# A change to a kernel

A Trainium2 kernel in raw Bass. Each change is traced through the code before it is run; then its result is given, and at the end why.

## The inputs

From the reference program:

~~~python
kernel_name = 'mk_conv_preact_d4_conv_nhwc384_d2d9ba'
~~~

The reference program's inputs, by name, type and shape:

~~~text
x: float32 [8, 8, 11, 384]
L0_conv_knowledge_mask: complex64 [8, 11, 384, 384]
L0_conv_polarization: float32 [8]
L0_conv_gauss_mean: float32 [8]
L0_conv_gauss_std: float32 [8]
L1_conv_knowledge_mask: complex64 [8, 11, 384, 384]
L1_conv_polarization: float32 [8]
L1_conv_gauss_mean: float32 [8]
L1_conv_gauss_std: float32 [8]
L2_conv_knowledge_mask: complex64 [8, 11, 384, 384]
L2_conv_polarization: float32 [8]
L2_conv_gauss_mean: float32 [8]
L2_conv_gauss_std: float32 [8]
L3_conv_knowledge_mask: complex64 [8, 11, 384, 384]
L3_conv_polarization: float32 [8]
L3_conv_gauss_mean: float32 [8]
L3_conv_gauss_std: float32 [8]
~~~

## The kernel

This version passes the check below. Parts that the changes do not touch are left out, as marked.

~~~python
import numpy as np
import concourse.bass as bass
import concourse.mybir as mybir
from contextlib import ExitStack
F32 = mybir.dt.float32
ALU = mybir.AluOpType
ACT = mybir.ActivationFunctionType
AX = mybir.AxisListType
B, N, C, S = 8, 8, 11, 384
LAYERS = 4
P = 128
BI = B * N
HALF = S // 2 + 1
REST = HALF - P
SCH = S // P
# ... lines 16 to 22 stand in the diff
TINY = 1e-17
GN_EPS = 1e-5
TWO_PI_HI = 6.28125
TWO_PI_LO = 2 * np.pi - 6.28125
ROUND = 12582912.0
COLS = {}
_at = 0
for _name, _n in (("ident", P), ("fold", P), ("samebatch", P), ("rows2", P), ("groupmean", BI),
                  ("pick16", 2 * B), ("spread8", P), ("onehot", N), ("rb", 2 * B), ("ones16", 2 * B)):
    COLS[_name] = (_at, _n)
    _at += _n
NCONST = _at
def constants():
# ... lines 36 to 39 left out
    ri, b, i = np.meshgrid(np.arange(2), np.arange(B), np.arange(N), indexing="ij")
    ri, b, i = ri.ravel(), b.ravel(), i.ravel()
    rb = np.repeat(np.arange(2), B), np.tile(np.arange(B), 2)
    put("ident", np.eye(P))
    put("fold", np.block([[np.eye(BI), -np.eye(BI)], [-np.eye(BI), np.eye(BI)]]))
    put("samebatch", (b[:BI, None] == b[None, :]) * 1.0)
    put("rows2", np.tile(np.eye(BI), (1, 2)))
    put("groupmean", (b[:BI, None] == b[None, :BI]) / (N * C * GE))
# ... lines 48 to 50 left out
    put("rb", np.eye(2 * B))
    put("ones16", np.ones((1, 2 * B)))
    s = np.arange(S)
    ang = 2 * np.pi * ((s[:, None] * s[None, :]) % S) / S
    dft = np.stack([np.cos(ang), -np.sin(ang)], 1).reshape(SCH, P, 2, S).transpose(1, 0, 2, 3)
    w = np.where((s == 0) | (s == S // 2), 1.0, 2.0)[:, None, None] / (S * N)
    inv = np.stack([np.cos(ang), -np.sin(ang)], 1) * w
    idft = np.zeros((P, 2, 2, S))
    idft[:, 0] = inv[:P]
    idft[P - REST:, 1] = inv[P:HALF]
    f = np.float32
    return (t.astype(f), np.ascontiguousarray(dft.reshape(P, -1)).astype(f),
            np.ascontiguousarray(idft.reshape(P, -1)).astype(f))
def smear_layers(nc, x, masks, pols, means, stds, const_d, dft_d, idft_d, out):
    ctx = ExitStack()
    with ctx:
        def sb(name, *shape):
            return ctx.enter_context(nc.sbuf_tensor(name, list(shape), F32))
        def ps(name, *shape):
            return ctx.enter_context(nc.psum_tensor(name, list(shape), F32))
        def sem(name):
            return ctx.enter_context(nc.semaphore(name))
        raw = sb("raw", P, RAW, SCH, 2 * S)
        squares = sb("squares", P, SCH, 2 * S)
        qsum = sb("qsum", P, SCH, S)
        wT = sb("wT", P, 4, SCH, S)
        expT = sb("expT", P, 2, SCH, S)
        kmax = sb("kmax", P, 4, SCH)
        negk = sb("negk", P, 4, SCH)
        zsum = sb("zsum", P, 4, SCH)
# ... lines 81 to 87 stand in the diff
        acc = sb("acc", P, 2, HALF)
        tmrow = sb("tmrow", 2 * B, N, HALF)
# ... lines 90 to 115 stand in the diff
        tiny2 = sb("tiny2", P, 1)
        gneps = sb("gneps", P, 1)
        pcol0 = sb("pcol0", N, 3, LAYERS)
        prow0 = sb("prow0", 1, 3, LAYERS, N)
        pcol = sb("pcol", P, 5, LAYERS)
        prow = sb("prow", 2 * B, 5, LAYERS, N)
        ptmp = sb("ptmp", P, 2, LAYERS * N)
        lcol = sb("lcol", P, 3)
        lrow = sb("lrow", 2 * B, 3, N)
        QT = ps("QT", P, SCH, 512)
        PA = ps("PA", P, 1024)
        PB = ps("PB", P, 1024)
        X = ps("X", P, 512)
        def con(name, rows):
            a, n = COLS[name]
            return cst[0:rows, a:a + n]
        ident = con("ident", P)
        SM = X[:, 0:HALF]
        TM = X[0:2 * B, SLOT:SLOT + HALF]
        raw_loaded = [sem(f"raw_loaded{k}") for k in range(RAW)]
        consts_loaded = sem("consts_loaded")
# ... lines 137 to 146 left out
        szT_ready = sem("szT_ready")
        szb_ready = sem("szb_ready")
        szrow_ready = sem("szrow_ready")
# ... lines 150 to 152 left out
        Et_ready = sem("Et_ready")
        smtm_ready = sem("smtm_ready")
        prod_ready = sem("prod_ready")
        tmrow_ready = sem("tmrow_ready")
        acc_done = sem("acc_done")
        Et_re_ready = sem("Et_re_ready")
# ... lines 159 to 168 left out
        centred_sq = sem("centred_sq")
        vtot_ready = sem("vtot_ready")
        var_psum = sem("var_psum")
        rstd_ready = sem("rstd_ready")
        dchot_ready = sem("dchot_ready")
        nb_psum = sem("nb_psum")
        corr_ready = sem("corr_ready")
        mix_exp = sem("mix_exp")
        mix_ready = sem("mix_ready")
        xn_ready = sem("xn_ready")
        xT_psum = sem("xT_psum")
        xT_ready = sem("xT_ready")
# ... lines 181 to 186 stand in the diff
        Yt_ready = sem("Yt_ready")
        y_psum = sem("y_psum")
        x_kept = sem("x_kept")
        pool_gate = sem("pool_gate")
        dve_gate = sem("dve_gate")
        x_final = sem("x_final")
        stored = sem("stored")
        class Tally:
            def __init__(self, per_layer, per_c):
                self.per_layer, self.per_c, self.n, self.base = per_layer, per_c, 0, 0
            def layer(self, l):
                if isinstance(self.base, int):
                    self.start = self.base + self.n
                self.base, self.n = l * (self.per_layer + C * self.per_c) + self.start, 0
            def channel(self, c):
                assert self.n == self.per_layer, (self.n, self.per_layer)
                self.base, self.n = self.base + self.per_layer + c * self.per_c, 0
            def end(self):
                assert self.n == self.per_c, (self.n, self.per_c)
# ... lines 206 to 212 stand in the diff
            return n + 1
        def wait(eng, s, value):
            if not isinstance(value, int) or value > 0:
                eng.wait_ge(s, value)
        def prologue(step):
            for g in range(-AHEAD, 0):
                step(0, g)
        block = ctx.enter_context(nc.Block())
        @block.sync
        def _(eng):
            def load(l, n, j, t):
                eng.dma_start(raw[:, j % RAW, :, :],
                              masks[l][j, n].rearrange("(m p) f -> p m f", p=P)).then_inc(raw_loaded[j % RAW], 16)
            for s in from_one:
# ... lines 227 to 233 stand in the diff
                for l in range(LAYERS):
                    eng.dma_start(pcol0[:, k, l:l + 1], par[l].rearrange("(i o) -> i o", o=1)).then_inc(consts_loaded, 16)
                    eng.dma_start(prow0[:, k, l, :], par[l].rearrange("(o i) -> o i", o=1)).then_inc(consts_loaded, 16)
            eng.dma_start(dft[:, :, :, :].rearrange("p a b s -> p (a b s)"), dft_d).then_inc(consts_loaded, 16)
            eng.dma_start(idft[:, :, :, :].rearrange("p a b s -> p (a b s)"), idft_d).then_inc(consts_loaded, 16)
            for j in range(4, RAW):
                load(0, 0, j, j)
            for l in range(LAYERS):
                with eng.Fori(1 if l == 0 else 0, C) as n:
                    it = n + l * C
                    for j in range(N):
                        eng.wait_ge(Et_ready, past((it - 1) * N + j + 1))
                        load(l, n, j, 0)
# ... lines 247 to 254 stand in the diff
        N_CONST_LOADS = 4 + 2 * 3 * LAYERS
        @block.scalar
        def _(eng):
            eng.preload_act_table_set("natural_log_exp_and_others")
            eng.wait_ge(consts_loaded, 16 * N_CONST_LOADS)
            eng.wait_ge(memset_done, 1)
            eng.wait_ge(trig_in, 1)
            eng.activation(pcol[:, 3:5, :], ptmp[:, 0:2, 0:LAYERS], ACT.Sin).then_inc(trig_out, 1)
            eng.wait_ge(trig_in, 2)
            eng.activation(prow[:, 3:5, :, :].rearrange("p a l i -> p a (l i)"), ptmp[0:2 * B, :, :],
                           ACT.Sin).then_inc(trig_out, 1)
            eng.preload_act_table_set("natural_log_exp_and_others")
            def take_squares(t, j):
                eng.wait_ge(raw_loaded[j % RAW], (t - (j % RAW)) * 2 + 16)
                wait(eng, qsum_ready, t)
                eng.activation(squares[:, :, :], raw[:, j % RAW, :, :], ACT.Square).then_inc(squares_ready, 1)
            def inverse_magnitude(t, j):
                eng.wait_ge(qT_ready, t + 1)
                wait(eng, Et_ready, past(t - 3))
                w = wT[:, j % 4, :, :]
                eng.activation(w, QT[:, :, 0:S], ACT.Ln, bias=tiny2[:, 0:1]).then_inc(ln_done, 1)
                eng.wait_ge(ln_done, t + 1)
                eng.activation(w, w, ACT.Exp, scale=-0.5).then_inc(rinv_ready, 1)
            def exponentials(t, j):
                eng.wait_ge(negk_ready, t + 1)
                for k in range(SCH):
# ... lines 281 to 305 stand in the diff
            prologue(step)
            with eng.Fori(0, LAYERS) as l:
                eng.wait_ge(mean_psum, l + 1)
                eng.activation(mean[:, :], PA[0:BI, 0:G], ACT.Copy).then_inc(mean_ready, 1)
# ... lines 310 to 316 stand in the diff
                eng.activation(rstd[:, :], rstd[:, :], ACT.Exp, scale=-0.5).then_inc(rstd_ready, 1)
                eng.wait_ge(corr_ready, l + 1)
                eng.activation(mixcol[:, :, :], mixcol[:, :, :], ACT.Square).then_inc(act_done, 1)
                eng.activation(mixrow[:, :, :, :], mixrow[:, :, :, :], ACT.Square).then_inc(act_done, 1)
# ... lines 321 to 335 stand in the diff
            def sum_squares(t):
                eng.wait_ge(squares_ready, t + 1)
                wait(eng, qT_ready, t)
                v = squares[:, :, :].rearrange("p m (t r) -> p m t r", r=2)
                eng.tensor_tensor(qsum[:, :, :], v[:, :, :, 0], v[:, :, :, 1], ALU.add).then_inc(qsum_ready, 1)
            def weights(t, j):
# ... lines 342 to 383 stand in the diff
                k = in_.shape[0]
                return eng.transpose(out, in_, cst[0:k, 0:k])
            eng.wait_ge(consts_loaded, 16 * N_CONST_LOADS)
            eng.matmul(PA[:, 0:3 * LAYERS], con("spread8", N), pcol0[:, :, :], start=True, stop=True)
            eng.matmul(PA[0:2 * B, 64:64 + 3 * LAYERS * N], con("ones16", 1), prow0[:, :, :, :],
                       start=True, stop=True).then_inc(params_ready, 1)
            def rows_of_sz(t):
                eng.wait_ge(szT_ready, t + 1)
                eng.wait_ge(Et_re_ready, t + 1)
                for u in range(2):
                    for k, n in ((0, P), (1, REST)):
                        last = turn(PA[:, u * HALF + k * P:u * HALF + k * P + n], szx[0:n, k, (1 - u) * BI:(3 - u) * BI])
                last.then_inc(szb_ready, 1)
            def transpose_squares(t):
                eng.wait_ge(qsum_ready, t + 1)
                wait(eng, kmax_done, t)
                for k in range(SCH):
                    for m in range(SCH):
                        last = turn(QT[:, k, m * P:(m + 1) * P], qsum[:, m, k * P:(k + 1) * P])
                last.then_inc(qT_ready, 1)
            def transpose_weights(t, j):
                eng.wait_ge(w_ready, t + 1)
                wait(eng, Et_ready, past(t))
                for m in range(SCH):
                    for k, n in ((0, P), (1, REST)):
                        last = turn(PB[:, m * SLOT + k * P:m * SLOT + k * P + n], wT[0:n, j % 4, k, m * P:(m + 1) * P])
                last.then_inc(wN_ready, 1)
            def transpose_raw(t, j, ri):
                if ri == 0:
                    wait(eng, szrow_ready, t)
                else:
                    eng.wait_ge(En_ready, t + 1)
                bank = (PA, PB)[ri]
                v = raw[:, j % RAW, :, :].rearrange("p m (t r) -> p m t r", r=2)
                for k in range(SCH):
                    for m, n in ((0, P), (1, REST)):
                        last = turn(bank[:, k * SLOT + m * P:k * SLOT + m * P + n], v[0:n, m, k * P:(k + 1) * P, ri])
                last.then_inc(rT_ready, 1)
            def products_sm(t, j):
                eng.wait_ge(En_ready, t + 1)
                wait(eng, prod_ready, past(t))
                wait(eng, tmrow_ready, past(t))
                for m in range(SCH):
                    for ri in range(2):
                        eng.matmul(SM, sig[:, m, (1 - ri) * BI:(3 - ri) * BI], En[:, j % 2, ri, m, :],
                                   start=(m == 0 and ri == 0), stop=(m == SCH - 1 and ri == 1))
            def products_tm(t, j):
# ... lines 431 to 447 stand in the diff
                if j + 1 >= 0:
# ... lines 449 to 459 stand in the diff
                    for ri in range(2):
                        for k in range(SCH):
# ... lines 462 to 473 stand in the diff
                eng.matmul(PB[0:BI, 0:G], con("groupmean", P), gtot[:, :], start=True, stop=True).then_inc(var_psum, 1)
                eng.wait_ge(dchot_ready, l + 1)
                eng.matmul(PA[:, 0:C * N], con("samebatch", BI), dchot[:, :, :], start=True, stop=True)
# ... lines 477 to 531 stand in the diff
                                                  (PA[0:2 * B, 64:64 + 3 * LAYERS * N],
                                                   prow[:, 0:3, :, :], 2 * B, LAYERS * N))):
                v = dst.rearrange("p a l -> p (a l)") if k == 0 else dst.rearrange("p a l i -> p (a l i)")
                ins = eng.tensor_copy(v, src)
                then(ins)
                pol, std = v[:, 0:w], v[:, 2 * w:3 * w]
                r, turns = ptmp[0:n, 0, 0:w], ptmp[0:n, 1, 0:w]
                then(eng.reciprocal(std, std))
                then(eng.tensor_scalar(turns, pol, 1 / (2 * np.pi), ROUND, ALU.mult, ALU.add))
                then(eng.tensor_scalar(turns, turns, ROUND, None, ALU.subtract))
                then(eng.scalar_tensor_tensor(r, turns, -TWO_PI_HI, pol, ALU.mult, ALU.add))
                then(eng.scalar_tensor_tensor(r, turns, -TWO_PI_LO, r, ALU.mult, ALU.add))
                then(eng.tensor_scalar(r, r, 3.1415925, -3.1415925, ALU.min, ALU.max))
                then(eng.tensor_scalar(turns, r, -1.0, None, ALU.mult))
                then(eng.tensor_tensor(turns, turns, r, ALU.max))
                then(eng.tensor_scalar(turns, turns, -1.0, np.pi / 2, ALU.mult, ALU.add))
                eng.tensor_scalar(turns, turns, 1.0, None, ALU.mult).then_inc(trig_in, 1)
                eng.wait_ge(trig_out, k + 1)
            eng.tensor_copy(zinv[:, 0:1], tiny2[:, :]).then_inc(params_read, 1)
            def magnitudes(t, j):
                eng.wait_ge(rinv_ready, t + 1)
                wait(eng, w_ready, t - 1)
                eng.sem_inc(dve_gate, 1)
                for k in range(SCH):
                    last = eng.tensor_tensor_reduce(expT[:, j % 2, k, :], QT[:, k, 0:S], wT[:, j % 4, k, :], 1.0, 0.0,
                                                    ALU.mult, ALU.max, kmax[:, j % 4, k:k + 1])
                last.then_inc(kmax_done, 1)
                eng.wait_ge(kmax_done, t + 1)
# ... lines 560 to 570 stand in the diff
                eng.wait_ge(wN_ready, t + 1)
                wait(eng, smtm_ready, past(t - 1))
                v = raw[:, j % RAW, :, :].rearrange("p m (t r) -> p m t r", r=2)
                eng.scalar_tensor_tensor(En[:, j % 2, 0, :, :], v[:, :, 0:HALF, 0], TINY, view(PB), ALU.add, ALU.mult)
                eng.tensor_tensor(En[:, j % 2, 1, :, :], v[:, :, 0:HALF, 1], view(PB), ALU.mult).then_inc(En_ready, 1)
            def mask_transposed(t, j, ri):
                eng.wait_ge(rT_ready, 2 * t + ri + 1)
                w = wT[:, j % 4, :, 0:HALF]
                if ri == 0:
                    eng.scalar_tensor_tensor(Et[:, j % 2, 0, :, :], view(PA), TINY, w, ALU.add, ALU.mult).then_inc(Et_re_ready, 1)
                else:
                    eng.tensor_tensor(Et[:, j % 2, 1, :, :], view(PB), w, ALU.mult).then_inc(Et_ready, 1)
            def products(t, j):
                eng.wait_ge(smtm_ready, past(t + 1))
                eng.wait_ge(szrow_ready, t + 1)
                wait(eng, acc_done, past(t))
# ... lines 587 to 596 stand in the diff
                if j + 3 >= 0:
# ... lines 598 to 627 stand in the diff
                    eng.wait_ge(centred_sq, PIECES * l + k + 1)
                    then(eng.tensor_reduce(vpart[:, k, :], v.rearrange("p c g e -> p g c e"), AX.XY, ALU.add))
                eng.tensor_reduce(gtot[0:BI, :], vpart[:, :, :].rearrange("p k g -> p g k"), AX.X, ALU.add).then_inc(vtot_ready, 1)
                eng.wait_ge(rstd_ready, l + 1)
                then(eng.scalar_tensor_tensor(gtmp[:, :, :], mean[:, :].unsqueeze(1).to_broadcast([BI, C, G]), -float(GE),
                                              gsum[:, :, :], ALU.mult, ALU.add))
                then(eng.tensor_tensor(gtmp[:, :, :], gtmp[:, :, :], rstd[:, :].unsqueeze(1).to_broadcast([BI, C, G]), ALU.mult))
                then(eng.tensor_reduce(dc[:, :], gtmp[:, :, :], AX.X, ALU.add))
                eng.tensor_tensor(dchot[:, :, :], dc[:, :].unsqueeze(2).to_broadcast([BI, C, N]),
                                  con("onehot", BI).unsqueeze(1).to_broadcast([BI, C, N]), ALU.mult).then_inc(dchot_ready, 1)
# ... lines 638 to 640 left out
                then(eng.tensor_copy(lrow[:, 2:3, :], prow[:, 3:4, l, :]))
                eng.wait_ge(nb_psum, l + 1)
                eng.tensor_copy(nb[:, :, :].rearrange("p c n -> p (c n)"), PA[:, 0:C * N])
                eng.tensor_copy(xi[:, :], PA[:, 96:96 + C])
                then(eng.tensor_copy(nb16[:, :, :].rearrange("p c n -> p (c n)"), PA[0:2 * B, 128:128 + C * N]))
                then(eng.tensor_tensor(mixcol[:, :, :], nb[:, :, :], xi[:, :].unsqueeze(2).to_broadcast([P, C, N]), ALU.mult))
                then(eng.tensor_scalar(mixcol[:, :, :], mixcol[:, :, :], 1.0 / S, lcol[:, 0:1], ALU.mult, ALU.subtract))
                eng.tensor_scalar(mixcol[:, :, :], mixcol[:, :, :], lcol[:, 1:2], None, ALU.mult)
                wait(eng, mixB_ready, past(l * C))
                then(eng.tensor_tensor(mixrow[:, :, :, :], nb16[:, :, :].unsqueeze(3).to_broadcast([2 * B, C, N, N]),
                                       nb16[:, :, :].unsqueeze(2).to_broadcast([2 * B, C, N, N]), ALU.mult))
                mr = mixrow[:, :, :, :].rearrange("p c j i -> p (c j) i")
                def row(k):
                    return lrow[:, k, :].unsqueeze(1).to_broadcast([2 * B, C * N, N])
                then(eng.scalar_tensor_tensor(mr, mr, 1.0 / S, row(0), ALU.mult, ALU.subtract))
                eng.tensor_tensor(mr, mr, row(1), ALU.mult).then_inc(corr_ready, 1)
                eng.wait_ge(act_done, 4 * l + 4)
                eng.wait_ge(mix_exp, l + 1)
                then(eng.tensor_reduce(keep[:, 0:C], mixcol[0:BI, :, :], AX.X, ALU.add))
                eng.tensor_scalar(keep[:, 0:C], keep[:, 0:C], -1.0 / N, 1.0, ALU.mult, ALU.add)
                eng.tensor_scalar(mixcol[:, :, :], mixcol[:, :, :], lcol[:, 2:3], None, ALU.mult)
                eng.tensor_tensor(mr, mr, row(2), ALU.mult).then_inc(mix_ready, 1)
                eng.wait_ge(mix_ready, l + 1)
                fetch(l * (C + 1), 0)
# ... lines 665 to 693 stand in the diff
    from concourse.bass_utils import run_bass_kernel_spmd as _run
    nc = _bacc.Bacc("TRN2", target_bir_lowering=False, num_devices=1)
    arrays = {}
    def give(name, a):
        arrays[name] = np.ascontiguousarray(a)
        return nc.dram_tensor(name, arrays[name].shape, F32, kind="ExternalInput").ap()
    x = give("x", inputs["x"])
    par = {k: [] for k in _PARAMS}
    for l in range(LAYERS):
# ... lines 703 to 708 left out
    out = nc.dram_tensor("out", (B, N, C, S), F32, kind="ExternalOutput").ap()
# ... lines 710 to 712 left out
~~~

## The check

Each version is built for the chip and then run in the instruction-level simulator with its race detector on. The run must end, and the outputs must be finite and agree with the reference within bounds. A version can fail by a data race, a semaphore race, a deadlock, NaN or inf, wrong values, a read of memory that it has not written, or a refusal by the build. The simulator fills memory that was never written with NaN and refuses most reads of bytes that still belong to an earlier tile.

## Change 1, to the kernel above

~~~diff
--- before.py
+++ after.py
@@ -16,7 +16,7 @@
 G, GE = 32, S // 32
 TILES = N * C * LAYERS
 RAW = 8
-PIECE = 3
+PIECE = 2
 PIECES = -(-C // PIECE)
 AHEAD = 4
 SLOT = 256
@@ -81,7 +81,7 @@
         zinv = sb("zinv", P, SCH)
         En = sb("En", P, 2, 2, SCH, HALF)
         Et = sb("Et", P, 2, 2, SCH, HALF)
-        szT = sb("szT", P, SCH, 3 * B)
+        szT = sb("szT", P, 2, SCH, 3 * B)
         szx = sb("szx", P, 2, 3 * BI)
         szrow = sb("szrow", P, 2, HALF)
         prod = sb("prod", P, 2, HALF)
@@ -90,26 +90,27 @@
         mixB = sb("mixB", 2 * B, N, P)
         mixrow = sb("mixrow", 2 * B, C, N, N)
         sig = sb("sig", P, SCH + 1, 3 * BI)
+        sigY = sb("sigY", P, 2, 3 * BI)
         signext = sb("signext", P, SCH + 1, 3 * BI)
         xT = sb("xT", P, SCH, BI)
-        xall = sb("xall", BI, C + 1, S)
+        xall = sb("xall", BI, C + 2, S)
         xn = sb("xn", P, S)
-        scr = sb("scr", BI, PIECE, S)
+        scr = sb("scr", P, PIECE, S)
         gsum = sb("gsum", BI, C, G)
-        gtmp = sb("gtmp", BI, C, G)
+        gtmp = scr[0:BI, 0, 0:C * G].rearrange("p (c g) -> p c g", g=G)
         gtot = sb("gtot", P, G)
         vpart = sb("vpart", BI, PIECES, G)
         mean = sb("mean", BI, G)
         rstd = sb("rstd", BI, G)
         dc = sb("dc", BI, C)
         dchot = sb("dchot", BI, C, N)
-        nb = sb("nb", P, C, N)
+        nb = scr[:, 1, 0:C * N].rearrange("p (c n) -> p c n", n=N)
         xi = sb("xi", P, C)
         nb16 = sb("nb16", 2 * B, C, N)
         mixcol = sb("mixcol", P, C, N)
         keep = sb("keep", BI, C + 1)
         Yt = sb("Yt", P, 2, P)
-        Ytmp = sb("Ytmp", P, 2, P)
+        Ytmp = scr[:, 0, 0:2 * P].rearrange("p (k q) -> p k q", k=2)
         cst = sb("cst", P, NCONST)
         dft = sb("dft", P, SCH, 2, S)
         idft = sb("idft", P, 2, 2, S)
@@ -181,6 +182,8 @@
         sig_psum = sem("sig_psum")
         signext_ready = sem("signext_ready")
         sig_ready = sem("sig_ready")
+        sigY_ready = sem("sigY_ready")
+        y_steps = sem("y_steps")
         mixB_ready = sem("mixB_ready")
         t1_psum = sem("t1_psum")
         ya_psum = sem("ya_psum")
@@ -206,7 +209,7 @@
             def next(self):
                 self.n += 1
                 return self.base + (self.n - 1)
-        from_one = (Et_ready, prod_ready, sig_psum, sig_ready, ya_psum, tmrow_ready,
+        from_one = (x_kept, szb_ready, y_psum, Et_ready, prod_ready, sig_psum, sig_ready, ya_psum, tmrow_ready,
                     smtm_ready, acc_done, xT_psum, mixB_ready, Yt_ready, t1_psum,
                     x_final)
         def past(n):
@@ -227,7 +230,7 @@
                 eng.sem_inc(s, 1)
             load(0, 0, 0, 0)
             eng.dma_start(cst[:, :], const_d).then_inc(consts_loaded, 16)
-            eng.dma_start(xall[:, 0:C, :], x.rearrange("b i c s -> (b i) c s")).then_inc(consts_loaded, 16)
+            eng.dma_start(xall[:, 1:C + 1, :], x.rearrange("b i c s -> (b i) c s")).then_inc(consts_loaded, 16)
             for j in range(1, 4):
                 load(0, 0, j, j)
             for k, par in enumerate((pols, means, stds)):
@@ -247,8 +250,8 @@
             for j in range(AHEAD):
                 eng.wait_ge(Et_ready, past(TILES - N + j + 1))
                 load(0, 0, j, 0)
-            eng.wait_ge(x_final, past(C * LAYERS))
-            eng.dma_start(out.rearrange("b i c s -> (b i) c s"), xall[:, 0:C, :]).then_inc(stored, 16)
+            eng.wait_ge(x_final, past((C + 1) * LAYERS))
+            eng.dma_start(out.rearrange("b i c s -> (b i) c s"), xall[:, 1:C + 1, :]).then_inc(stored, 16)
             eng.wait_ge(stored, 16)
             for j in range(AHEAD):
                 eng.wait_ge(raw_loaded[j], 16 * (TILES // RAW + 1))
@@ -281,25 +284,33 @@
                     a = expT[:, j % 2, k, :]
                     e = eng.activation(a, a, ACT.Exp, bias=negk[:, j % 4, k:k + 1], accum_out=zsum[:, j % 4, k:k + 1])
                 e.then_inc(exp_ready, 1)
+            def rows_of_sz(t, j, c):
+                eng.wait_ge(szb_ready, past(t + 1))
+                eng.wait_ge(prod_ready, past(t))
+                eng.activation(szrow[:, :, :], PA[:, 0:2 * HALF], ACT.Copy,
+                               scale=mixcol[:, c, j:j + 1]).then_inc(szrow_ready, 1)
             def step(base, j, c=None):
                 t = base + j
-                if c is not None:
-                    eng.wait_ge(szb_ready, t + 1)
-                    wait(eng, prod_ready, past(t))
-                    eng.activation(szrow[:, :, :], PA[:, 0:2 * HALF], ACT.Copy,
-                                   scale=mixcol[:, c, j:j + 1]).then_inc(szrow_ready, 1)
                 if j + 4 >= 0:
                     take_squares(t + 4, j + 4)
+                if c is not None:
+                    if j == 4:
+                        fetch_x(c[1])
+                    if j == 5:
+                        fetch_sig(c[1], c[2])
+                    rows_of_sz(t, j, c[0])
                 if j + 3 >= 0:
                     inverse_magnitude(t + 3, j + 3)
                 if j + 2 >= 0:
                     exponentials(t + 2, j + 2)
-            def fetch(f, copies):
+            def fetch_x(f):
                 eng.wait_ge(xT_psum, past(f + 1))
-                wait(eng, sig_psum, past(f))
-                eng.activation(xT[:, :, :], PA[:, 0:S].rearrange("p (k r) -> p k r", r=P)[:, :, 0:BI], ACT.Copy).then_inc(xT_ready, 1)
+                eng.wait_ge(sig_psum, past(f))
+                eng.activation(xT[:, :, :], PA[:, 0:S].rearrange("p (k r) -> p k r", r=P)[:, :, 0:BI],
+                               ACT.Copy).then_inc(xT_ready, 1)
+            def fetch_sig(f, copies):
                 eng.wait_ge(sig_psum, past(f + 1))
-                wait(eng, sig_ready, past(copies))
+                eng.wait_ge(sig_ready, past(copies))
                 view = PB[:, 0:(SCH + 1) * 2 * BI].rearrange("p (a b) -> p a b", a=SCH + 1)
                 eng.activation(signext[:, :, BI:3 * BI], view, ACT.Copy)
                 eng.activation(signext[:, :, 0:BI], view[:, :, BI:2 * BI], ACT.Copy, scale=-1.0).then_inc(signext_ready, 1)
@@ -310,7 +321,7 @@
                 for k in range(PIECES):
                     n = min(PIECE, C - PIECE * k)
                     eng.wait_ge(centred, PIECES * l + k + 1)
-                    eng.activation(scr[:, 0:n, :], scr[:, 0:n, :], ACT.Square).then_inc(centred_sq, 1)
+                    eng.activation(scr[0:BI, 0:n, :], scr[0:BI, 0:n, :], ACT.Square).then_inc(centred_sq, 1)
                 eng.wait_ge(var_psum, l + 1)
                 eng.activation(rstd[:, :], PB[0:BI, 0:G], ACT.Ln, bias=gneps[0:BI, 0:1]).then_inc(act_done, 1)
                 eng.wait_ge(act_done, 4 * l + 1)
@@ -321,15 +332,14 @@
                 eng.wait_ge(act_done, 4 * l + 3)
                 eng.activation(mixcol[:, :, :], mixcol[:, :, :], ACT.Exp, scale=-0.5).then_inc(act_done, 1)
                 eng.activation(mixrow[:, :, :, :], mixrow[:, :, :, :], ACT.Exp, scale=-0.5).then_inc(mix_exp, 1)
-                fetch(l * (C + 1), l * C)
+                fetch_x(l * (C + 1))
+                fetch_sig(l * (C + 1), l * C)
                 with eng.Fori(0, C) as c:
                     it = l * C + c
                     for j in range(N):
                         if j == 0:
                             eng.wait_ge(mix_ready, l + 1)
-                        step(it * N, j, c)
-                        if j == 3:
-                            fetch(it + l + 1, it + 1)
+                        step(it * N, j, (c, it + l + 1, it + 1))
         @block.gpsimd
         def _(eng):
             eng.wait_ge(consts_loaded, 16 * N_CONST_LOADS)
@@ -342,42 +352,39 @@
                 eng.wait_ge(exp_ready, t + 1)
                 w = wT[:, j % 4, :, :]
                 eng.tensor_tensor(w, w, expT[:, j % 2, :, :], ALU.mult).then_inc(w_ready, 1)
-            def sum_over_j(t, j, it):
+            def sum_over_j(t, j, f):
                 eng.wait_ge(prod_ready, past(t + 1))
                 if j == 0:
-                    wait(eng, ya_psum, past(it))
+                    eng.wait_ge(ya_psum, past(f + 1))
                     eng.sem_inc(pool_gate, 1)
                     eng.tensor_copy(acc[:, :, :], prod[:, :, :]).then_inc(acc_done, 1)
                 else:
                     eng.wait_ge(acc_done, past(t))
                     eng.tensor_tensor(acc[:, :, :], acc[:, :, :], prod[:, :, :], ALU.add).then_inc(acc_done, 1)
-            def step(base, j, it=None):
+            def step(base, j, f=None):
                 t = base + j
                 if j + 4 >= 0:
                     sum_squares(t + 4)
+                if f is not None and j > 0:
+                    sum_over_j(t - 1, j - 1, f)
                 if j + 2 >= 0:
                     weights(t + 2, j + 2)
-                if it is not None:
-                    sum_over_j(t, j, it)
             prologue(step)
             with eng.Fori(0, LAYERS) as l:
                 with eng.Fori(0, C) as c:
                     it = l * C + c
-                    eng.wait_ge(signext_ready, it + l + 1)
-                    eng.wait_ge(smtm_ready, past(it * N))
-                    eng.wait_ge(Yt_ready, past(it))
-                    eng.sem_inc(pool_gate, 1)
-                    eng.tensor_copy(sig[:, :, :], signext[:, :, :]).then_inc(sig_ready, 1)
+                    f = it + l
                     for j in range(N):
-                        if j == 1:
+                        if j == 2:
                             eng.wait_ge(mix_ready, l + 1)
-                            eng.wait_ge(t1_psum, past(it))
+                            eng.wait_ge(t1_psum, past(f + 1))
                             eng.tensor_tensor(
                                 mixB[:, :, :].rearrange("p j (r i) -> p j r i", i=N),
                                 con("rb", 2 * B).unsqueeze(1).unsqueeze(3).to_broadcast([2 * B, N, 2 * B, N]),
                                 mixrow[:, c, :, :].unsqueeze(2).to_broadcast([2 * B, N, 2 * B, N]),
                                 ALU.mult).then_inc(mixB_ready, 1)
-                        step(it * N, j, it)
+                        step(it * N, j, f)
+                    sum_over_j(it * N + N - 1, N - 1, f)
         @block.tensor
         def _(eng):
             def turn(out, in_):
@@ -431,17 +438,22 @@
                 eng.wait_ge(Et_ready, past(t + 1))
                 for k in range(SCH):
                     for ri in range(2):
-                        last = eng.matmul(TM, szT[:, k, (1 - ri) * B:(3 - ri) * B], Et[:, j % 2, ri, k, :],
+                        last = eng.matmul(TM, szT[:, j % 2, k, (1 - ri) * B:(3 - ri) * B], Et[:, j % 2, ri, k, :],
                                           start=(k == 0 and ri == 0), stop=(k == SCH - 1 and ri == 1))
                 last.then_inc(smtm_ready, 1)
-            def step(base, j, it=None):
+            def step(base, j, it=None, f=None):
                 t = base + j
-                if it is not None:
-                    rows_of_sz(t)
                 if j + 3 >= 0:
                     transpose_squares(t + 3)
+                if it is not None:
+                    between(t, j, it, f)
                 if j + 1 >= 0:
                     transpose_weights(t + 1, j + 1)
+                if it is not None:
+                    if j == 0:
+                        eng.wait_ge(sig_ready, past(it + 1))
+                    rows_of_sz(t)
+                if j + 1 >= 0:
                     transpose_raw(t + 1, j + 1, 0)
                 if it is not None:
                     products_sm(t, j)
@@ -449,11 +461,12 @@
                     transpose_raw(t + 1, j + 1, 1)
                 if it is not None:
                     products_tm(t, j)
-            def fetch(f):
+            def fetch_x(f):
                 eng.wait_ge(xn_ready, f + 1)
                 for k in range(SCH):
                     last = turn(PA[:, k * P:(k + 1) * P], xn[:, k * P:(k + 1) * P])
                 last.then_inc(xT_psum, 1)
+            def fetch_sig(f):
                 eng.wait_ge(xT_ready, f + 1)
                 for m in range(SCH + 1):
                     s0 = m * P if m < SCH else REST
@@ -462,12 +475,51 @@
                             last = eng.matmul(PB[:, (2 * m + ri) * BI:(2 * m + ri + 1) * BI], dft[:, k, ri, s0:s0 + P],
                                               xT[:, k, :], start=(k == 0), stop=(k == SCH - 1))
                 last.then_inc(sig_psum, 1)
+            def finish_smears(it):
+                eng.wait_ge(Et_re_ready, it * N + 1)
+                eng.wait_ge(mixB_ready, past(it))
+                eng.wait_ge(tmrow_ready, past(it * N))
+                for k, s0 in ((0, 0), (1, REST)):
+                    for j in range(N):
+                        last = eng.matmul(PA[:, k * P:(k + 1) * P], tmrow[:, j, s0:s0 + P], mixB[:, j, :],
+                                          start=(j == 0), stop=(j == N - 1))
+                last.then_inc(t1_psum, 1)
+                eng.wait_ge(acc_done, past(it * N))
+                eng.wait_ge(Et_ready, past(it * N + 1))
+                for k, s0 in ((0, 0), (1, REST)):
+                    for ri in range(2):
+                        a = k * P + ri * BI
+                        last = eng.matmul(PB[:, a:a + BI], acc[:, ri, s0:s0 + P], con("fold", P)[:, ri * BI:(ri + 1) * BI],
+                                          start=True, stop=True)
+                last.then_inc(ya_psum, 1)
+            def finish_y(f):
+                eng.wait_ge(Yt_ready, past(f + 1))
+                for k in range(2):
+                    for ri in range(2):
+                        last = eng.matmul(PA[0:BI, 0:S], Yt[:, k, ri * BI:(ri + 1) * BI], idft[:, k, ri, :],
+                                          start=(k == 0 and ri == 0), stop=(k == 1 and ri == 1))
+                last.then_inc(y_psum, 1)
+            def between(t, j, it, f):
+                if j == 0:
+                    finish_smears(it)
+                    eng.wait_ge(Yt_ready, past(f + 1))
+                if j == 2:
+                    eng.wait_ge(Et_re_ready, t + 1)
+                    finish_y(f)
+                    eng.wait_ge(x_final, past(f + 1))
+                if j == 4:
+                    eng.wait_ge(Et_re_ready, t + 1)
+                    fetch_x(f + 1)
+                if j == 5:
+                    eng.wait_ge(Et_ready, past(t + 1))
+                    fetch_sig(f + 1)
+                    eng.wait_ge(signext_ready, f + 2)
             eng.wait_ge(params_read, 1)
             prologue(step)
             with eng.Fori(0, LAYERS) as l:
                 eng.wait_ge(gtot_ready, l + 1)
                 eng.wait_ge(Et_re_ready, l * C * N + 1)
-                eng.wait_ge(x_final, past(l * C))
+                eng.wait_ge(x_final, past(l * (C + 1)))
                 eng.matmul(PA[0:BI, 0:G], con("groupmean", P), gtot[:, :], start=True, stop=True).then_inc(mean_psum, 1)
                 eng.wait_ge(vtot_ready, l + 1)
                 eng.wait_ge(Et_ready, past(l * C * N + 1))
@@ -477,55 +529,30 @@
                 eng.matmul(PA[:, 96:96 + C], con("rows2", BI), dc[:, :], start=True, stop=True)
                 eng.matmul(PA[0:2 * B, 128:128 + C * N], con("pick16", BI), dchot[:, :, :],
                            start=True, stop=True).then_inc(nb_psum, 1)
-                fetch(l * (C + 1))
+                fetch_x(l * (C + 1))
+                fetch_sig(l * (C + 1))
                 with eng.Fori(0, C) as c:
                     it = l * C + c
                     for j in range(N):
-                        if j == 0:
-                            eng.wait_ge(sig_ready, past(it + 1))
-                            eng.wait_ge(x_final, past(it))
-                        if j == 4:
-                            eng.wait_ge(signext_ready, it + l + 2)
-                        step(it * N, j, it)
-                        if j == 3:
-                            eng.wait_ge(Et_re_ready, it * N + j + 2)
-                            eng.wait_ge(Et_ready, past(it * N + j + 2))
-                            fetch(it + l + 1)
-                    eng.wait_ge(tmrow_ready, past((it + 1) * N))
-                    eng.wait_ge(mixB_ready, past(it + 1))
-                    eng.wait_ge(Et_re_ready, (it + 1) * N + 1)
-                    for k, s0 in ((0, 0), (1, REST)):
-                        for j in range(N):
-                            last = eng.matmul(PA[:, k * P:(k + 1) * P], tmrow[:, j, s0:s0 + P], mixB[:, j, :],
-                                              start=(j == 0), stop=(j == N - 1))
-                    last.then_inc(t1_psum, 1)
-                    eng.wait_ge(acc_done, past((it + 1) * N))
-                    eng.wait_ge(Et_ready, past((it + 1) * N + 1))
-                    for k, s0 in ((0, 0), (1, REST)):
-                        for ri in range(2):
-                            a = k * P + ri * BI
-                            last = eng.matmul(PB[:, a:a + BI], acc[:, ri, s0:s0 + P], con("fold", P)[:, ri * BI:(ri + 1) * BI],
-                                              start=True, stop=True)
-                    last.then_inc(ya_psum, 1)
-                    eng.wait_ge(Yt_ready, past(it + 1))
-                    for k in range(2):
-                        for ri in range(2):
-                            last = eng.matmul(PA[0:BI, 0:S], Yt[:, k, ri * BI:(ri + 1) * BI], idft[:, k, ri, :],
-                                              start=(k == 0 and ri == 0), stop=(k == 1 and ri == 1))
-                    last.then_inc(y_psum, 1)
+                        step(it * N, j, it, it + l)
+                finish_smears(l * C + C)
+                finish_y(l * (C + 1) + C)
         @block.vector
         def _(eng):
-            chain = Tally(per_layer=16, per_c=2 * N + 3)
+            chain = Tally(per_layer=18, per_c=2 * N + 1)
             def then(ins):
                 n = chain.next()
                 ins.then_inc(dve_done, 1)
                 eng.wait_ge(dve_done, n + 1)
             eng.memset(tiny2[:, :], TINY * TINY)
-            eng.memset(gneps[:, :], GN_EPS)
             eng.memset(keep[:, :], 0.0)
             eng.memset(xn[:, :], 0.0)
             eng.memset(gtot[:, :], 0.0)
-            eng.memset(xall[:, C, :], 0.0).then_inc(memset_done, 1)
+            eng.memset(xall[:, 0, :], 0.0)
+            eng.memset(xall[:, C + 1, :], 0.0)
+            for a in (acc, tmrow, mixB, sig):
+                eng.memset(a[:, :, :], 0.0)
+            eng.memset(gneps[:, :], GN_EPS).then_inc(memset_done, 1)
             eng.wait_ge(memset_done, 1)
             eng.wait_ge(params_ready, 1)
             for k, (src, dst, n, w) in enumerate(((PA[:, 0:3 * LAYERS], pcol[:, 0:3, :], P, LAYERS),
@@ -560,11 +587,12 @@
                 eng.tensor_scalar(negk[:, j % 4, :], kmax[:, j % 4, :], -1.0, None, ALU.mult).then_inc(negk_ready, 1)
             def scaled_signal(t, j):
                 eng.wait_ge(exp_ready, t + 1)
+                eng.wait_ge(szb_ready, past(t))
                 then(eng.reciprocal(zinv[:, :], zsum[:, j % 4, :]))
                 v = sig[:, 0:SCH, :].rearrange("p k (q i) -> p k q i", i=N)[:, :, :, j]
-                then(eng.tensor_tensor(szT[:, :, :], v, zinv[:, :].unsqueeze(2).to_broadcast([P, SCH, 3 * B]), ALU.mult))
+                then(eng.tensor_tensor(szT[:, j % 2, :, :], v, zinv[:, :].unsqueeze(2).to_broadcast([P, SCH, 3 * B]), ALU.mult))
                 eng.tensor_copy(szx[:, :, :].rearrange("p k (q i) -> p k q i", i=N),
-                                szT[:, 0:2, :].unsqueeze(3).to_broadcast([P, 2, 3 * B, N])).then_inc(szT_ready, 1)
+                                szT[:, j % 2, 0:2, :].unsqueeze(3).to_broadcast([P, 2, 3 * B, N])).then_inc(szT_ready, 1)
             def view(bank):
                 return bank[:, 0:SCH * SLOT].rearrange("p (k s) -> p k s", s=SLOT)[:, :, 0:HALF]
             def mask_natural(t, j):
@@ -587,10 +615,39 @@
                 eng.tensor_tensor(prod[:, :, :], szrow[:, :, :], SM.unsqueeze(1).to_broadcast([P, 2, HALF]),
                                   ALU.mult).then_inc(prod_ready, 1)
                 eng.tensor_copy(tmrow[:, j, :], TM).then_inc(tmrow_ready, 1)
-            def step(base, j, it=None):
+            def finish_smears(f):
+                eng.wait_ge(t1_psum, past(f + 1))
+                t1 = PA[:, 0:2 * P].rearrange("p (k q) -> p k q", k=2)
+                for ri in range(2):
+                    eng.tensor_tensor(Yt[:, :, ri * BI:(ri + 1) * BI], t1[:, :, ri * BI:(ri + 1) * BI],
+                                      sigY[:, :, BI:2 * BI], ALU.mult)
+                eng.tensor_tensor(Ytmp[:, :, 0:BI], t1[:, :, BI:2 * BI], sigY[:, :, 0:BI], ALU.mult)
+                eng.tensor_tensor(Ytmp[:, :, BI:2 * BI], t1[:, :, 0:BI], sigY[:, :, 2 * BI:3 * BI],
+                                  ALU.mult).then_inc(y_steps, 1)
+                eng.wait_ge(y_steps, 2 * f + 1)
+                eng.tensor_tensor(Yt[:, :, :], Yt[:, :, :], Ytmp[:, :, :], ALU.add).then_inc(y_steps, 1)
+                eng.wait_ge(y_steps, 2 * f + 2)
+                eng.wait_ge(ya_psum, past(f + 1))
+                eng.tensor_tensor(Yt[:, :, :], Yt[:, :, :], PB[:, 0:2 * P].rearrange("p (k q) -> p k q", k=2),
+                                  ALU.add).then_inc(Yt_ready, 1)
+            def finish_x(f, row):
+                eng.wait_ge(y_psum, past(f + 1))
+                eng.wait_ge(x_kept, past(f))
+                eng.tensor_tensor(xall[:, row, :], xall[:, row, :], PA[0:BI, 0:S], ALU.add).then_inc(x_final, 1)
+            def keep_signal(f):
+                eng.wait_ge(Yt_ready, past(f))
+                eng.sem_inc(dve_gate, 1)
+                eng.tensor_copy(sigY[:, :, :], sig[:, 0:SCH + 1:SCH, :]).then_inc(sigY_ready, 1)
+            def step(base, j, it=None, f=None, row=None):
                 t = base + j
                 if it is not None:
                     scaled_signal(t, j)
+                    if j > 0:
+                        products(t - 1, j - 1)
+                    if j == 0:
+                        finish_smears(f)
+                    if j == 2:
+                        finish_x(f, row)
                 if j + 1 >= 0:
                     mask_natural(t + 1, j + 1)
                     mask_transposed(t + 1, j + 1, 0)
@@ -598,30 +655,28 @@
                     magnitudes(t + 3, j + 3)
                 if j + 1 >= 0:
                     mask_transposed(t + 1, j + 1, 1)
-                if it is not None:
-                    products(t, j)
             def fetch(f, c):
                 wait(eng, xT_psum, past(f))
                 def gv(a):
                     return a.rearrange("p (g e) -> p g e", e=GE)
                 def gb(a):
                     return a.unsqueeze(2).to_broadcast([BI, G, GE])
-                then(eng.tensor_tensor(gv(xn[0:BI, :]), gv(xall[:, c, :]), gb(mean[:, :]), ALU.subtract))
+                then(eng.tensor_tensor(gv(xn[0:BI, :]), gv(xall[:, c + 1, :]), gb(mean[:, :]), ALU.subtract))
                 eng.tensor_tensor(gv(xn[0:BI, :]), gv(xn[0:BI, :]), gb(rstd[:, :]), ALU.mult).then_inc(xn_ready, 1)
                 eng.wait_ge(xn_ready, f + 1)
-                eng.scalar_tensor_tensor(xall[:, c, :], xn[0:BI, :], keep[:, :].unsqueeze(2)[:, c, :], xall[:, c, :],
+                eng.scalar_tensor_tensor(xall[:, c + 1, :], xn[0:BI, :], keep[:, :].unsqueeze(2)[:, c, :], xall[:, c + 1, :],
                                          ALU.mult, ALU.add).then_inc(x_kept, 1)
             eng.wait_ge(consts_loaded, 16 * N_CONST_LOADS)
             prologue(step)
             with eng.Fori(0, LAYERS) as l:
                 chain.layer(l)
-                xg = xall[:, 0:C, :].rearrange("p c (g e) -> p c g e", e=GE)
+                xg = xall[:, 1:C + 1, :].rearrange("p c (g e) -> p c g e", e=GE)
                 then(eng.tensor_reduce(gsum[:, :, :], xg, AX.X, ALU.add))
                 eng.tensor_reduce(gtot[0:BI, :], gsum[:, :, :].rearrange("p c g -> p g c"), AX.X, ALU.add).then_inc(gtot_ready, 1)
                 eng.wait_ge(mean_ready, l + 1)
                 for k in range(PIECES):
                     n = min(PIECE, C - PIECE * k)
-                    v = scr[:, 0:n, :].rearrange("p c (g e) -> p c g e", e=GE)
+                    v = scr[0:BI, 0:n, :].rearrange("p c (g e) -> p c g e", e=GE)
                     eng.tensor_tensor(v, xg[:, PIECE * k:PIECE * k + n, :, :],
                                       mean[:, :].unsqueeze(1).unsqueeze(3).to_broadcast([BI, n, G, GE]),
                                       ALU.subtract).then_inc(centred, 1)
@@ -665,29 +720,24 @@
                 with eng.Fori(0, C) as c:
                     it = l * C + c
                     chain.channel(c)
+                    f = it + l
+                    keep_signal(f)
+                    eng.wait_ge(sigY_ready, f + 1)
+                    eng.wait_ge(signext_ready, f + 1)
+                    eng.tensor_copy(sig[:, :, :], signext[:, :, :]).then_inc(sig_ready, 1)
+                    eng.wait_ge(sig_ready, past(it + 1))
                     for j in range(N):
-                        if j == 0:
-                            eng.wait_ge(sig_ready, past(it + 1))
-                        step(it * N, j, it)
+                        step(it * N, j, it, f, c)
                         if j == 3:
-                            fetch(it + l + 1, c + 1)
-                    s = sig[:, 0:SCH + 1:SCH, :]
-                    t1 = PA[:, 0:2 * P].rearrange("p (k q) -> p k q", k=2)
-                    eng.wait_ge(t1_psum, past(it + 1))
-                    for ri in range(2):
-                        eng.tensor_tensor(Yt[:, :, ri * BI:(ri + 1) * BI], t1[:, :, ri * BI:(ri + 1) * BI],
-                                          s[:, :, BI:2 * BI], ALU.mult)
-                    eng.tensor_tensor(Ytmp[:, :, 0:BI], t1[:, :, BI:2 * BI], s[:, :, 0:BI], ALU.mult)
-                    then(eng.tensor_tensor(Ytmp[:, :, BI:2 * BI], t1[:, :, 0:BI], s[:, :, 2 * BI:3 * BI], ALU.mult))
-                    then(eng.tensor_tensor(Yt[:, :, :], Yt[:, :, :], Ytmp[:, :, :], ALU.add))
-                    eng.wait_ge(ya_psum, past(it + 1))
-                    eng.tensor_tensor(Yt[:, :, :], Yt[:, :, :], PB[:, 0:2 * P].rearrange("p (k q) -> p k q", k=2),
-                                      ALU.add).then_inc(Yt_ready, 1)
-                    eng.wait_ge(y_psum, it + 1)
-                    eng.wait_ge(x_kept, it + l + 1)
-                    eng.tensor_tensor(xall[:, c, :], xall[:, c, :], PA[0:BI, 0:S], ALU.add).then_inc(x_final, 1)
-                    eng.wait_ge(x_final, past(it + 1))
+                            fetch(f + 1, c + 1)
+                    products(it * N + N - 1, N - 1)
                     chain.end()
+                f = l * (C + 1) + C
+                keep_signal(f)
+                eng.wait_ge(sigY_ready, f + 1)
+                finish_smears(f)
+                finish_x(f, C)
+                eng.wait_ge(x_final, past(f + 1))
 _PARAMS = ("knowledge_mask", "polarization", "gauss_mean", "gauss_std")
 def kernel(**inputs):
     import concourse.bacc as _bacc
~~~

### Trace

**Step 1. The diff in order.**
- `PIECE` goes 3→2, so `PIECES` goes 4→6.
- `szT` gains a `j % 2` slot. `sigY` is new. `xall` has C+2 rows. `scr` becomes P×2×384, and `gtmp`, `nb` and `Ytmp` become views of it.
- New semaphores are `sigY_ready` and `y_steps`. `x_kept`, `szb_ready` and `y_psum` join `from_one`.
- Sync: x is loaded into rows 1..C, and the store waits `x_final` at (C+1)*LAYERS.
- Scalar: `rows_of_sz` moves after `take_squares`; `fetch` splits into `fetch_x` (j=4, reads PA) and `fetch_sig` (j=5, reads PB).
- Pool: `sum_over_j` lags one step, the `sig` copy leaves, and `mixB` is built at j=2.
- Tensor: `between` holds `finish_smears` (j=0; PA, PB), `finish_y` (j=2; PA), `fetch_x` (j=4; PA) and `fetch_sig` (j=5; PB). `rows_of_sz` moves after `transpose_weights`.
- Vector: new memsets, `finish_smears`, `finish_x`, `keep_signal`, and `products` lagging one step. The tally becomes 18 and 2N+1.

**Step 2. Space and views.** In floats per partition: `szT` +72, `sigY` +384, `xall` +384, `scr` −384, `gtmp` −352, `nb` −88, `Ytmp` −256. The net is −240, so space shrinks. `gtmp` needs 11*32 = 352 of 384, `nb` 88 and `Ytmp` 256, so each fits its `scr` row.

**Step 3. Do the views collide in time?** Pieces are of 2,2,2,2,2,1 channels. Each reduction of `scr` follows `centred_sq` and ends in `then`. `gtmp` is written after `rstd_ready` and last read by the `dc` reduce inside `then`. `nb` (row 1) is read by the `mixcol` multiply, also in `then`. `Ytmp` (row 0) is read by the add signalling `y_steps`, which is awaited at `2 * f + 2`. The next layer's centring follows on the same engine. No overlap remains.

**Step 4. Tally.** Per channel, `scaled_signal` has two `then` calls over 8 steps, 16, plus one in `fetch`: 17 = 2N+1. Per layer, two more pieces give 16+2 = 18. Both asserts hold on what is printed.

**Step 5. Rows and the idle turn.** At c=0 of layer 0, f=0: `keep_signal` copies `sig`, which `for a in (acc, tmrow, mixB, sig)` zeroed. All four are three-dimensional, so `a[:, :, :]` is legal. `finish_x(f, row)` with row=c adds zero to row 0, which is also memset. At c=5 it adds channel 4's y into row 5, which is channel 4. After the loop, f = l*(C+1)+11−... must be corrected: f = l*(C+1)+C, and row C=11 holds channel 10. `fetch(f + 1, c + 1)` at c=10 touches row 12 of 0..12 with `keep[:, 11]`, which is zeroed. In later layers the idle turn adds a finite leftover to row 0, which is never stored.

**Step 6. Does a channel boundary deadlock?** Take layer 0, c=1, so it=1, f=1, t=8. Tensor `finish_smears(1)` waits `Et_re_ready` 9, made by Vector's `mask_transposed(8, 8, 0)` in its step 7. It waits `tmrow_ready` past(8), from `products(7, 7)` after Vector's loop, and `acc_done` past(8), from Pool's trailing `sum_over_j`. Vector passes `keep_signal` (Yt of f=0 exists) and `sig_ready`, then `scaled_signal(8)` with `exp_ready` 9 and `szb_ready` past(8), both from earlier steps. It then enters `finish_smears(1)`, which needs only Tensor's `t1_psum` and `ya_psum`. Tensor then passes its `Yt_ready` wait. No cycle forms.

**Step 7. A middle step, t=3.** Vector's `products(2, 2)` needs `smtm_ready` from Tensor step 2, `szrow_ready` 3 and `acc_done` past(2), which Pool gives at its step 2. Scalar's `rows_of_sz(3)` needs `prod_ready` past(3), just made. Tensor's `transpose_raw(4, 4, 0)` waits `szrow_ready` 4, which protects the rows in PA. This progresses.

**Step 8. PA at j=0 and j=2.** `t1` lies in PA columns 0:256 and `ya` in PB. After them, `eng.wait_ge(Yt_ready, past(f + 1))` holds Tensor until Vector has read both. At j=2, `eng.wait_ge(Et_re_ready, t + 1)` clears the old PA reader, `finish_y` writes `PA[0:BI, 0:S]`, and `eng.wait_ge(x_final, past(f + 1))` holds the next PA write until Vector's read. Both uses are fenced before and after.

**Step 9. PA at j=4.** The same question: who holds Tensor after `fetch_x(f + 1)`? In layer 0, c=0, t=4, f+1=1, Tensor does:
- `wait_ge(Et_re_ready, 5)`, `wait_ge(xn_ready, 2)`, three transposes into `PA[:, 0:384]`, increment of `xT_psum`;
- `transpose_weights(5, 5)`: waits `w_ready` 6 and `Et_ready` past(5), writes PB;
- `rows_of_sz(4)`: waits `szT_ready` 5 and `Et_re_ready` 5, then `turn(PA[:, u * HALF + k * P:...])`, columns 0:386.

The reader is Scalar's `fetch_x(1)`: `wait_ge(xT_psum, past(2))`, then a copy of `PA[:, 0:S]` into `xT`, increment of `xT_ready`. Tensor's only `xT_ready` wait is the first line of `fetch_sig`, at j=5, after the rows were written.

**Step 10. Is there an indirect order?** `w_ready` 6 comes from Pool's `weights(5, 5)` in its step 3, fed by `exponentials` in Scalar's step 3, before the copy. `Et_ready` past(5) and `Et_re_ready` 5 come from Vector's step 3. `szT_ready` 5 comes from `scaled_signal(4, 4)`, which waits `exp_ready` 5 and `szb_ready` past(4); both precede Scalar's step 4. `wN_ready` and `transpose_squares(7)` do not involve the copy either. The first Tensor wait depending on it is `transpose_raw`'s `szrow_ready` 5, after the rows. So the Scalar read of PA and the Tensor write to PA are unordered in every channel. The old code fetched as one unit, and the `xT_ready` wait came before any further PA write. The Trainium skill's PSUM page says a TensorE write and a ScalarE read on one bank × quadrant at once raise a collision, so this is also a bank conflict; wrong `xT` data may follow.

**Step 11. Remaining places.** PB at j=5 is fenced by `Et_ready` past(t+1) before and `signext_ready` f+2 after. `mixB` at j=2 waits `t1_psum` past(f+1). `acc` at j=0 waits `ya_psum` past(f+1). `tmrow` follows Vector's `t1_psum` wait. `szT` slot reuse is covered by later `smtm_ready` waits. The layer-start `fetch_x` is followed directly by `fetch_sig` and its `xT_ready` wait, so only the in-loop split is open.

**Step 12. Weighing.** Counts, rows, space and progress hold. The one fault is PA at j=4, met in the first channel and open on every schedule. Corrupted values would come only after it. The forecast is a reported data race on PA between Tensor's `rows_of_sz` transposes and Scalar's `fetch_x` copy.

Verdict before the run: it fails with a data race (chance of passing: 4 in 100).

### Result

The version failed with a data race.

~~~text
PsumBankConflict: PSUM bank conflict (core 0): PE WRITE(PB) and the earlier Activation READ(PB) both use PSUM bank 5, partitions 0-31, and nothing orders them: the earlier instruction is Activation instruction #34 and engine PE is only synchronized with Activation instructions through #32.
Prior Instruction I-527 : ACT Activation out=[dt.float32@signext_set:[[768, 128], [192, 4], [1, 64]]] in=[dt.float32@PB_set+64:[[1024, 128], [128, 4], [1, 64]], 0, -1, 0] func=ActivationFunctionType.Copy  update:S[signext_ready]++1
Current Instruction I-1064 :  PE Matmult wait:S[Et_ready]>=R[PE_tmp_1061] out=[dt.float32@PB_set:[[1024, 128], [1, 64]]] in=[dt.float32@cst_set+128:[[760, 128], [1, 64]], dt.float32@acc_set:[[386, 128], [1, 128]]] start_tensor_calc=True stop_tensor_calc=True tile_size=(128, 128) tile_position=(0, 0) 
~~~

## Trying a fix

The message pairs Activation #34, the scaled `signext` copy that reads PB and increments `signext_ready`, with the `acc`/`fold` matmul of `finish_smears`, which writes PB behind its `Et_ready` wait. PE knows Activation only through #32. After the layer-start `fetch_sig(l * (C + 1))`, Tensor reaches `finish_smears(it)` at j=0. Its waits there concern `mixB`, `tmrow`, `acc` and mask reads, never `signext_ready`. Change 1 moved `sig_ready` past(it+1), which had fenced this, behind `between`. A repair must supply `signext_ready` l*(C+1)+1 directly after that `fetch_sig`; waiting for `sig_ready` earlier would needlessly add Vector's copy. The same slip stands in PA at j=4, as steps 9 and 10 found: Tensor needs `xT_ready` f+2 before `rows_of_sz`. Step 11 checked only the layer-start `fetch_x`, not the PB read.

~~~diff
--- before.py
+++ after.py
@@ -511,4 +511,5 @@
                     eng.wait_ge(Et_re_ready, t + 1)
                     fetch_x(f + 1)
+                    eng.wait_ge(xT_ready, f + 2)
                 if j == 5:
                     eng.wait_ge(Et_ready, past(t + 1))
@@ -532,4 +533,5 @@
                 fetch_x(l * (C + 1))
                 fetch_sig(l * (C + 1))
+                eng.wait_ge(signext_ready, l * (C + 1) + 1)
                 with eng.Fori(0, C) as c:
                     it = l * C + c
~~~

Scalar's f-numbered fetch raises `signext_ready` to f+1 and `xT_ready` to f+1, so the two new counts name exactly the copies that read PB and PA. Scalar reaches both copies on work from earlier steps: `take_squares(t + 4)` needs only Pool's previous step, and `sig_ready` past(l*C) is already there. No cycle is visible, and no later increment can come before its wait. The remaining risk is a third fault hidden in the lagged products or in a left-out line. Chance of passing: 84 in 100.

The patched version passed the check.

The run confirms that the two waits together satisfy the check; neither was tested alone, and nothing was run on a chip. The patch cures both races. It gives up some overlap: `transpose_squares` and the `t1` matmuls now wait for the `signext` copies, and `transpose_weights` at j=4 for the `xT` copy. "needs only Pool's previous step" is false: `take_squares` also waits `raw_loaded`. "must supply" the count "directly after that `fetch_sig`" is stricter than needed: the wait may stand anywhere before the `acc`/`fold` matmul, which is the first write to PB after the layer-start `fetch_sig`. No further place to mend shows.

## Why change 1 failed

The deciding rule is on the Trainium skill's PSUM page: a TensorE write and a ScalarE read of one bank × quadrant must be ordered. By that page an overlap on a chip raises `PSUM_COLLISION` and can spoil the data read. No chip run is shown.

Before the change Tensor waited `sig_ready` ahead of `step` at j=0, and Pool raised that only after `signext_ready`. In PA, `fetch` went straight on to its `xT_ready` wait before anything else was written there.

The trace in hindsight. The outcome was reached by another pair than the reported one: steps 9 and 10 rest on PA at j=4, while the message names PB at j=0.

Step 11, "only the in-loop split is open", is false: the `xT_ready` wait covers the layer-start PA copy, but not the PB copies. Step 8's close, "Both uses are fenced before and after", holds for PA only: the `ya` write to PB, which that step also names, has no fence before it on a layer's first trip. Step 12, "The one fault is PA at j=4", is false: there are two, and the PB one comes first, at t=0 against t=4. Step 2, "The net is −240", is false: `vpart` grows by 64 with `PIECES` going from 4 to 6, so the net is −176. Space still shrinks, and the outcome does not turn on it.

The PA race of steps 9 and 10 stands in the code: `rows_of_sz(4)` needs only `szT_ready` 5 and `Et_re_ready` 5. The message does not show it. The patched version removes it with `eng.wait_ge(xT_ready, f + 2)`, though no run reported it by itself.

To carry over. When work from a loop's end is moved to the next iteration's start, check the first trip too: for each buffer or PSUM bank it writes, find the wait that covers the reader left by the code before the loop, and see whether that wait still precedes the moved write.
